# A change to a kernel

A Trainium2 kernel in Tile. Each change is traced through the code before it is run; then its result is given, and at the end why.

## The inputs

From the reference program:

~~~python
kernel_name = 'mk_perceiver_d2_seqx_r4_8e91da'
~~~

The reference program's inputs, by name, type and shape:

~~~text
x: float32 [32, 64, 256]
ctx_1024: float32 [32, 1601, 256]
mask_BxS2_ik0: int32 [32, 1601]
L0_xattn_wq: float32 [256, 256]
L0_xattn_bq: float32 [256]
L0_xattn_wk: float32 [256, 256]
L0_xattn_bk: float32 [256]
L0_xattn_wv: float32 [256, 256]
L0_xattn_bv: float32 [256]
L0_xattn_wo: float32 [256, 256]
L0_xattn_bo: float32 [256]
L0_attn_basis_q: float32 [32, 256]
L0_attn_phase_q: float32 [256, 32]
L0_attn_amp_q: float32 [256, 32]
L0_attn_basis_k: float32 [32, 256]
L0_attn_phase_k: float32 [256, 32]
L0_attn_amp_k: float32 [256, 32]
L0_attn_basis_v: float32 [32, 256]
L0_attn_phase_v: float32 [256, 32]
L0_attn_amp_v: float32 [256, 32]
L0_attn_basis_o: float32 [32, 256]
L0_attn_phase_o: float32 [256, 32]
L0_attn_amp_o: float32 [256, 32]
L0_ffn_Wg: float32 [256, 1]
L0_ffn_Wq: float32 [256, 256]
L0_ffn_Wk: float32 [256, 256]
L0_ffn_Wv: float32 [256, 256]
L0_ffn_Wo: float32 [256, 256]
L1_xattn_q_w: float32 [256, 256]
L1_xattn_q_b: float32 [256]
L1_xattn_k_w: float32 [256, 256]
L1_xattn_k_b: float32 [256]
L1_xattn_v_w: float32 [256, 256]
L1_xattn_v_b: float32 [256]
L1_attn_ln_gamma: float32 [256]
L1_attn_ln_beta: float32 [256]
L1_attn_w_qkv: float32 [256, 3072]
L1_attn_w_out: float32 [1024, 256]
L1_attn_log_temp: float32 [1]
L1_ffn_Wq: float32 [256, 512]
L1_ffn_bq: float32 [512]
L1_ffn_bn_gamma: float32 [64]
L1_ffn_bn_beta: float32 [64]
L1_ffn_sub_key0: float32 [32, 32]
L1_ffn_sub_key1: float32 [32, 32]
L1_ffn_expert_down: float32 [256, 256]
L1_ffn_expert_up: float32 [256, 256]
~~~

## The kernel

This version passes the check below. Parts that the changes do not touch are left out, as marked.

~~~python
import math
from contextlib import ExitStack
import concourse.bass as bass
import concourse.tile as tile
from concourse import bass_isa, mybir
from concourse._compat import with_exitstack
from concourse.masks import make_identity
F32 = mybir.dt.float32
F32R = mybir.dt.float32r
BF16 = mybir.dt.bfloat16
I32 = mybir.dt.int32
AF = mybir.ActivationFunctionType
ALU = mybir.AluOpType
AX = mybir.AxisListType
PSUM = bass.MemoryType.PSUM
DRAM = bass.MemoryType.DRAM
P = 128
NB, NQ, D = 32, 64, 256
NT = NB * NQ // P
# ... lines 20 to 26 left out
KG = 3 * P
# ... lines 28 to 31 left out
INNER = 1024
MAGIC = 12582912.0
NEG = -1.0e30
class Kernel:
    def __init__(self, ctx, tc, ins, out):
        self.tc, self.nc, self.ins, self.out = tc, tc.nc, ins, out
        self.flip = 0
        nc = self.nc
        self.const = ctx.enter_context(tc.tile_pool(name="const", bufs=1))
        self.X = self.const.tile([P, NT, D], F32, tag="X", name="X")
# ... lines 42 to 45 left out
        self.mhalf = self.const.tile([P, NT], F32, tag="mhalf", name="mhalf")
        nc.gpsimd.memset(self.mhalf, -0.5)
        self.sc = ctx.enter_context(tc.tile_pool(name="sa1_sc", bufs=1))
        keep = ctx.enter_context(tc.tile_pool(name="keep", bufs=1, space=DRAM))
        self.hd = keep.tile([P, NT, D], F32, tag="hd", name="hd")
        self.wid = keep.tile([2, P, 3 * INNER], BF16, tag="wid", name="wid")
        self.wod = keep.tile([P, 8, D], BF16, tag="wod", name="wod")
        self.mh = self.const.tile([P, NT], F32, tag="mh", name="mh")
    def evac(self, dst, src):
        self.flip ^= 1
        if self.flip:
            self.nc.scalar.copy(dst, src)
        else:
            self.nc.vector.tensor_copy(dst, src)
    def load_natural(self, dst, src):
        self.nc.sync.dma_start(dst, src.rearrange("(n p) m -> p n m", p=P))
    def load_cols(self, pool, src, n, name):
        t = pool.tile([P, n], F32, tag=name, name=name)
        with self.nc.allow_non_contiguous_dma(reason="a bias, once"):
            self.nc.sync.dma_start(t, src.rearrange("(n p) -> p n", p=P))
        return t
    def load_row(self, pool, src, n, name):
        t = pool.tile([P, n], F32, tag=name, name=name)
        self.nc.sync.dma_start(t, src.unsqueeze(0).to_broadcast([P, n]))
        return t
    def load_weight(self, pool, name):
        w = pool.tile([P, 2, D], F32, tag=name, name=name)
        self.load_natural(w, self.ins[name])
        return w
    def load_weight_T(self, pool, ps, name):
        raw = pool.tile([P, 2, D], F32, tag="wraw", name=f"raw_{name}", bufs=2)
        self.load_natural(raw, self.ins[name])
# ... lines 78 to 86 left out
    def inv_sqrt(self, pool, var, eps, name):
        nc = self.nc
        shape = list(var.shape)
        v = pool.tile(shape, F32, tag="isq_v", name=f"{name}_v")
        y = pool.tile(shape, F32, tag="isq_y", name=f"{name}_y")
        t = pool.tile(shape, F32, tag="isq_t", name=f"{name}_t")
# ... lines 93 to 100 left out
    def norm_stats(self, pool, src, name):
        nc = self.nc
        st = pool.tile([P, NT, 6], F32, tag="ln_st", name=f"{name}_st")
        mv = pool.tile([P, NT, 2], F32, tag="ln_mv", name=f"{name}_mv")
        for t in range(NT):
            nc.vector.bn_stats(st[:, t, :], src[:, t, :])
            nc.vector.bn_aggr(mv[:, t, :], st[:, t, :])
        return mv, self.inv_sqrt(pool, mv[:, :, 1], 1e-5, name)
    def layernorm_T(self, pool, ps, dst, name):
        nc = self.nc
        mv, rstd = self.norm_stats(pool, self.X, name)
        for g in range(4):
            xn = pool.tile([P, 4, D], F32, tag="ln_xn", name=f"{name}_xn{g}", bufs=2)
            for i in range(4):
                t = 4 * g + i
                nc.vector.tensor_scalar(
                    xn[:, i, :], self.X[:, t, :], mv[:, t, 0:1], rstd[:, t : t + 1],
                    ALU.subtract, ALU.mult,
                )
            for cc in range(2):
# ... lines 121 to 125 left out
                self.evac(dst[:, cc, g * 512 : (g + 1) * 512], tp)
    def project(self, ps, w, xT, col, n, name):
        t = ps.tile([P, 512], F32, tag="mm", name=name)
        for cc in range(2):
            self.nc.tensor.matmul(
                t[:, :n], w[:, cc, col : col + P], xT[:, cc, :], start=(cc == 0), stop=(cc == 1)
            )
        return t
    def rsqrt(self, pool, var, eps, name):
        nc = self.nc
        shape = list(var.shape)
        v = pool.tile(shape, F32, tag="rq_v", name=f"{name}_v")
        y = pool.tile(shape, F32, tag="rq_y", name=f"{name}_y")
        t = pool.tile(shape, F32, tag="rq_t", name=f"{name}_t")
        nc.gpsimd.tensor_scalar(v, var, eps, None, ALU.add)
        nc.gpsimd.tensor_tensor(y, v, self.mhalf[:, : shape[1]], ALU.pow)
# ... lines 142 to 146 left out
    def split_fp32r(self, pool, src, name, tag):
        nc = self.nc
        hi = pool.tile(list(src.shape), F32R, tag=f"{tag}_hi", name=f"{name}_hi")
        lo = pool.tile(list(src.shape), F32R, tag=f"{tag}_lo", name=f"{name}_lo")
        nc.vector.tensor_copy(hi, src)
        nc.vector.tensor_tensor(lo, src, hi.bitcast(F32), ALU.subtract)
        return hi, lo
    def cosine(self, pool, dst, ph, name, tags):
        nc = self.nc
        shape = list(ph.shape)
# ... lines 157 to 159 left out
        n = pool.tile(shape, F32, tag=tags[0], name=f"{name}_n")
        r = pool.tile(shape, F32, tag=tags[1], name=f"{name}_r")
# ... lines 162 to 168 left out
        nc.scalar.activation(dst, r, AF.Sin)
# ... lines 170 to 173 left out
    def load_x(self, t, n):
        xin = self.ins["x"].rearrange("b q d -> (b q) d").rearrange("(t p) d -> p t d", p=P)
        self.nc.sync.dma_start(self.X[:, t : t + n, :], xin[:, t : t + n, :])
    def biases(self, wp, n, which):
        b = self.WNAMES[n][3]
        got = []
        for x in which:
            full = self.ins[b % x if n else b + x]
            if x == "v":
                got.append(self.load_row(wp, full, D, f"b{x}{n}"))
            else:
                got.append(self.load_cols(wp, full, 2, f"b{x}{n}"))
        return got
    def stream_setup(self, wp, bg, bank):
        nc, ins = self.nc, self.ins
        self.wo = self.load_weight(wp, "L0_xattn_wo")
        self.bo = self.load_row(wp, ins["L0_xattn_bo"], D, "bo0")
# ... lines 191 to 196 left out
        ph = bg.tile([P, 2, 4 * NH], F32, tag="kz", name="ph")
        am = bg.tile([P, 2, 4 * NH], F32, tag="pT", name="am")
        bas = bg.tile([P, D], F32, tag="kT", name="bas")
        for i, x in enumerate("qkvo"):
            sl = slice(i * NH, (i + 1) * NH)
            self.load_natural(ph[:, :, sl], ins[f"L0_attn_phase_{x}"])
            self.load_natural(am[:, :, sl], ins[f"L0_attn_amp_{x}"])
            nc.sync.dma_start(bas[sl], ins[f"L0_attn_basis_{x}"])
            yield
        self.wff = [self.load_weight(wp, f"L0_ffn_W{x}") for x in "qkvo"]
        self.wg = self.load_cols(wp, ins["L0_ffn_Wg"].rearrange("n o -> (n o)"), 2, "wg")
        self.own = wp.tile([P, 8], F32, tag="own", name="own")
        nc.vector.tensor_reduce(
            self.own, self.ident.rearrange("p (h d) -> p h d", d=16), AX.X, ALU.add
# ... lines 211 to 258 left out
        for c0 in (0, half):
            n = min(half, NK - c0)
            mi = bg.tile([NB, half], I32, tag="kz", name=f"mi{c0}")
            nc.sync.dma_start(mi[:, :n], ins["mask_BxS2_ik0"][:, c0 : c0 + n])
            yield
            yield
            mf = bg.tile([NB, half], BF16, tag="pT", name=f"mf{c0}")
            nc.vector.tensor_scalar(mf[:, :n], mi[:, :n], 0.0, NEG, ALU.is_gt, ALU.mult)
            nc.sync.dma_start(self.rows[:, 0, c0 : c0 + n], mf[:, :n])
        yield
    def temperature(self):
        nc, sc = self.nc, self.sc
        lt = sc.tile([P, 1], F32, tag="lt", name="sa1_lt")
        nc.sync.dma_start(lt, self.ins["L1_attn_log_temp"].unsqueeze(0).to_broadcast([P, 1]))
        yield
        yield
        temp = self.exact_exp(sc, lt, "sa1_ex")
        yield
        tr = sc.tile([P, 1], F32, tag="tr", name="sa1_tr")
        tg = sc.tile([P, 1], F32, tag="tg", name="sa1_tg")
        nc.vector.tensor_scalar(temp, temp, 4096.0, None, ALU.mult)
        nc.vector.tensor_scalar(tr, temp, MAGIC, None, ALU.add)
        nc.vector.tensor_scalar(tr, tr, MAGIC, None, ALU.subtract)
        nc.vector.tensor_tensor(tg, tr, temp, ALU.is_gt)
        nc.vector.tensor_tensor(tr, tr, tg, ALU.subtract)
        nc.vector.tensor_scalar(temp, tr, 1.0 / 4096.0, None, ALU.mult)
        self.temp = temp
        yield
    def affine_grids(self, bg):
        nc = self.nc
        self.gb = []
        for i, x in enumerate(("gamma", "beta")):
            row = self.wo[:, i, :]
            nc.sync.dma_start(
                row, self.ins[f"L1_attn_ln_{x}"].unsqueeze(0).to_broadcast([P, D])
            )
            yield
            yield
            m = self.sc.tile([P, 1], F32, tag="gb_m", name=f"sa1_{x}_m")
# ... lines 298 to 304 stand in the diff
            self.gb.append(row)
            yield
# ... lines 307 to 332 stand in the diff
    def weight_grid(self, which, got):
        m = self.all_max(self.sc, got, f"{which}_am")
# ... lines 335 to 349 stand in the diff
            nc.sync.dma_start(dst, r)
# ... lines 351 to 357 stand in the diff
            mv = small.tile([P, 2, 2], F32, tag="mv", name=f"{name}_mv")
            nc.vector.bn_stats(st[:, 0, :], src)
            nc.vector.bn_aggr(mv[:, 0, :], st[:, 0, :])
            rstd = self.rsqrt(small, mv[:, 0:1, 1], 1e-5, name)
            yield
            nc.vector.tensor_scalar(h, src, mv[:, 0, 0:1], rstd, ALU.subtract, ALU.mult)
        nc.gpsimd.tensor_tensor(h, h, self.gb[0], ALU.mult)
        nc.gpsimd.tensor_tensor(h, h, self.gb[1], ALU.add)
        yield
        yield
        nc.vector.tensor_reduce(
            self.mh[:, t : t + 1], h, AX.X, ALU.max, apply_absolute_value=True
        )
        nc.sync.dma_start(self.hd[:, t, :], h)
        yield
    def stream(self):
        nc, tc, ins = self.nc, self.tc, self.ins
        with ExitStack() as ctx:
            def pool(tag, bufs=1, **kw):
                return ctx.enter_context(tc.tile_pool(name=f"st_{tag}", bufs=bufs, **kw))
            wp = pool("wp")
            dram = pool("dram", space=DRAM)
            inp = pool("in", 2)
            kq = pool("kq", 2)
            kp_ = pool("kst", 3)
            vp_ = pool("v", 2)
            pt = pool("pt", 3)
            small = pool("s", 4)
            work = pool("w", 2)
            bg = pool("bg", 1)
# ... lines 388 to 404 left out
            def normed(g, name):
                x = self.X[:, 2 * g : 2 * g + 2, :]
                st = small.tile([P, 2, 6], F32, tag="st", name=f"{name}_st{g}")
                mv = small.tile([P, 2, 2], F32, tag="mv", name=f"{name}_mv{g}")
# ... lines 409 to 411 left out
                rstd = self.rsqrt(small, mv[:, :, 1], 1e-5, f"{name}_rs{g}")
# ... lines 413 to 427 left out
                xT = bg.tile([P, 2, 2 * P], F32, tag="xT", name=f"{name}_xT{g}")
                nc.scalar.copy(xT, tp.rearrange("p (c n) -> p c n", c=2))
                yield
                return xT
            def project(dst, w, xT, name):
                t = bank(name).rearrange("p (c n) -> p c n", c=2)
                for oc in range(2):
                    for cc in range(2):
                        nc.tensor.matmul(
                            t[:, oc, :], w[:, cc, oc * P : (oc + 1) * P], xT[:, cc, :],
# ... lines 438 to 441 left out
            def queries(n, g):
                name = f"xa{n}"
                if g == 0 and n == 1:
                    self.load_natural(self.wq, ins[self.WNAMES[n][0]])
                xT = yield from normed(g, name)
                qp = project(None, self.wq, xT, f"{name}_qp{g}")
# ... lines 448 to 466 left out
                for s, part in enumerate(QPARTS):
                    nc.sync.dma_start(
                        q[16 * s : 16 * s + 16], qd[part].rearrange("(h d) n -> d h n", d=16)
                    )
                if n == 1:
                    nc.gpsimd.memset(q[96:97], 1.0)
                qsts[NG * n + g] = q
                yield
            def heads_out(raw, name, f=""):
                tp = bank(f"{name}_ot").rearrange("p (h d) -> p h d", d=32)
                for q4 in range(4):
                    nc.tensor.transpose(
                        tp[:, 4 * q4 : 4 * q4 + 4, :].rearrange("p h d -> p (h d)"),
                        raw[:, 2 * q4 : 2 * q4 + 2, :].rearrange("p b q -> p (b q)"), self.ident,
                    )
                rs = small.tile([P, 16], F32, tag="rs", name=f"{name}_rc")
                nc.vector.reciprocal(rs, tp[:, :, 16])
                o = bg.tile([P, 16, 16], F32, tag=f + "o", name=f"{name}_o")
                nc.vector.tensor_tensor(
                    o, tp[:, :, :16], rs.unsqueeze(2).to_broadcast([P, 16, 16]), ALU.mult
                )
                yield
                return o.rearrange("p h d -> p (h d)")
            def flipped(o, name, f=""):
                tp = bank(f"{name}_oT").rearrange("p (c n) -> p c n", n=P)
                for c in range(2):
                    nc.tensor.transpose(tp[:, c, :], o[:, c * P : (c + 1) * P], self.ident)
                oT = bg.tile([P, 2, P], F32, tag=f + "oT", name=f"{name}_oTs")
                nc.scalar.copy(oT, tp[:, :2, :])
                yield
                return oT
            def finish(n, t):
# ... lines 499 to 504 stand in the diff
                x = self.X[:, t, :]
                if n == 1:
                    nc.vector.tensor_tensor(x, x, o, ALU.add)
                    return
                yield
                oT = yield from flipped(o, name, "f")
                ao = bank(f"{name}_ao")
                for c in range(2):
                    nc.tensor.matmul(
                        ao[:, :D], oT[:, c, :], self.wo[:, c, :], start=(c == 0), stop=(c == 1)
                    )
                nc.vector.tensor_tensor(o, ao[:, :D], self.bo, ALU.add)
                nc.vector.tensor_tensor(x, x, o, ALU.add)
                yield
            def attention(g, name, qT, kT, mask, out):
                def own_keys(t, c):
                    kz = bg.tile([P, 2, 8, NQ], F32, tag="kz", name=f"{name}_kz{g}_{t}_{c}")
                    for b in range(2):
                        nc.gpsimd.tensor_tensor(
                            kz[:, b],
                            kT[:, c, (2 * t + b) * NQ : (2 * t + b + 1) * NQ]
                            .unsqueeze(1).to_broadcast([P, 8, NQ]),
                            self.own.unsqueeze(2).to_broadcast([P, 8, NQ]), ALU.mult,
                        )
                        yield
                    return kz
                for t in range(2):
                    e = bg.tile([P, 2, 8, NQ], F32, tag="e", name=f"{name}_e{g}_{t}")
                    kz = yield from own_keys(t, 0)
                    for c in range(2):
                        sp = bank(f"{name}_s{g}_{t}_{c}").rearrange("p (h k) -> p h k", k=NQ)
                        if mask is not None:
                            nc.tensor.matmul(
                                sp, self.blkb,
# ... lines 539 to 541 left out
                        for b in range(2):
                            n = 2 * t + b
                            nc.tensor.matmul(
                                sp[64 * b : 64 * b + 64], qT[:, c, n * NQ : (n + 1) * NQ],
                                kz[:, b].rearrange("p h k -> p (h k)"),
                                start=mask is None, stop=True,
                            )
                        mx = small.tile([P, 8], F32, tag="mx8", name=f"{name}_mx{g}_{t}_{c}")
                        nc.vector.tensor_reduce(mx, sp, AX.X, ALU.max)
                        nc.vector.tensor_tensor(
                            e[:, c], sp, mx.unsqueeze(2).to_broadcast([P, 8, NQ]), ALU.subtract
# ... lines 553 to 555 left out
                        if c == 0:
                            kz = yield from own_keys(t, 1)
                    yield
                    pT = bg.tile([P, 8, P], F32, tag="pT", name=f"{name}_pT{g}_{t}")
                    for c in range(2):
# ... lines 561 to 567 left out
                        nc.scalar.copy(pT[:, 4 * c : 4 * c + 4, :], tp)
                        yield
                    av = bank(f"{name}_av{g}_{t}").rearrange("p (s q) -> p s q", q=NQ)
                    for b in range(2):
                        for q4 in range(4):
                            for hh in range(4):
                                p, j = (4 * q4 + hh) // 2, hh % 2
                                r = slice(64 * j, 64 * j + 64)
                                nc.tensor.matmul(
                                    av[32 * hh : 32 * hh + 32, 2 * q4 + b, :],
                                    self.v2[r, 2 * t + b, p, :],
                                    pT[r, p, 64 * b : 64 * b + 64], start=True, stop=True,
                                )
                    raw = bg.tile([P, 8, NQ], F32, tag="kz", name=f"{name}_raw{g}_{t}")
                    nc.scalar.copy(raw, av)
                    yield
                    o = yield from heads_out(raw, f"{name}_{g}_{t}")
                    oT = yield from flipped(o, f"{name}_{g}_{t}")
                    yield from out(t, oT)
            def values(g, name, xT, w, cols):
                vp = bank(f"{name}_v{g}").rearrange("p (b n) -> p b n", n=P)
                nc_ = len(w)
                for b in range(4):
                    for j in range(2):
                        for cc in range(nc_):
                            nc.tensor.matmul(
                                vp[64 * j : 64 * j + 64, b, :],
                                xT[cc][:, b * NQ : (b + 1) * NQ],
# ... lines 596 to 601 left out
            def self0(g):
                xT = yield from normed(g, "sa0")
                rp = bank(f"sa0_rp{g}")
                for cc in range(2):
                    nc.tensor.matmul(
                        rp[: 3 * NH, : 2 * P], self.basT[:, cc, : 3 * NH], xT[:, cc, :],
# ... lines 608 to 632 left out
                def out(t, oT):
# ... lines 634 to 644 left out
                    x = self.X[:, 2 * g + t, :]
                    nc.vector.tensor_tensor(x, x, ao[:, :D], ALU.add)
                    yield
                yield from attention(g, "sa0", qT, kT, None, out)
            def ffn0(g):
                xT = yield from normed(g, "ff0")
                zp = bank(f"ff0_z{g}")
                for t in range(2):
                    for cc in range(2):
                        nc.tensor.matmul(
                            zp[:, t : t + 1], xT[:, cc, t * P : (t + 1) * P],
                            self.wg[:, cc : cc + 1], start=(cc == 0), stop=(cc == 1),
                        )
                def two(tag):
                    return small.tile([P, 2], F32, tag=f"ff_{tag}", name=f"ff0_{tag}{g}")
# ... lines 660 to 684 left out
                nc.vector.tensor_reduce(own, dg, AX.X, ALU.add)
# ... lines 686 to 692 left out
                nc.vector.tensor_reduce(rank, row, AX.X, ALU.add)
# ... lines 694 to 703 left out
                qp = project(None, self.wff[0], xT, f"ff0_qp{g}")
# ... lines 705 to 707 left out
                kp = project(None, self.wff[1], xT, f"ff0_kp{g}")
# ... lines 709 to 712 left out
                values(g, "ff0", [xT[:, 0, :], xT[:, 1, :]], [wv[:, 0, :], wv[:, 1, :]], None)
                yield
                def out(t, oT):
# ... lines 716 to 721 left out
                    x = self.X[:, 2 * g + t, :]
# ... lines 723 to 726 left out
                yield from attention(g, "ff0", qT, kT, mask, out)
            def load(b, g):
                c0, n = KEYGROUPS[g]
                raw = inp.tile([P, 2, KG], F32, tag="raw", name=f"raw{b}_{g}")
                nc.sync.dma_start(
                    raw[:, :, : n * P],
                    ins["ctx_1024"][b % NB, :, c0 * P : (c0 + n) * P].rearrange(
# ... lines 734 to 737 left out
            def split(b, g, raw):
                n = KEYGROUPS[g][1] * P
                hi = inp.tile([P, 2, KG], F32R, tag="chi", name=f"chi{b}_{g}")
                lo = inp.tile([P, 2, KG], F32R, tag="clo", name=f"clo{b}_{g}")
                nc.vector.tensor_copy(hi[:, :, :n], raw[:, :, :n])
                nc.gpsimd.tensor_tensor(
                    lo[:, :, :n], raw[:, :, :n], hi[:, :, :n].bitcast(F32), ALU.subtract
                )
                return hi, lo
            kds, vs, ksts = {}, {}, {}
            seq = [(b, g) for b in range(2 * NB) for g in range(len(KEYGROUPS))]
            def weight(n, x):
                raw = inp.tile([P, 2, D], F32, tag="raw", name=f"wraw{n}_{x}")
                self.load_natural(raw, ins[self.WNAMES[n][x]])
# ... lines 752 to 754 left out
            def projections():
                parts = {0: split(*seq[0], raws.pop(0))}
                wk = cut(wraw.pop(), 0, 1)
                wv = None
                raws[1] = load(*seq[1])
                wraw.append(weight(0, 2))
                for i, (b, g) in enumerate(seq):
# ... lines 762 to 764 left out
                    if b % NB == 0 and g == 0:
                        parts[i + 1] = split(*seq[i + 1], raws.pop(i + 1))
                        if b == 0:
                            wv = cut(wraw.pop(), 0, 2)
# ... lines 769 to 781 left out
                    if i + 1 < len(seq) and i + 1 in raws:
                        parts[i + 1] = split(*seq[i + 1], raws.pop(i + 1))
                    hi, lo = parts.pop(i)
# ... lines 785 to 787 left out
                    for oc in range(2):
# ... lines 789 to 791 left out
                        for cc in range(2):
                            for w, x in ((0, hi), (0, lo), (1, hi)):
# ... lines 794 to 814 left out
                    for i0 in range(0, n, 2):
                        two = min(2, n - i0)
                        vp = ps_m.tile([P, 2, D], F32, tag="mm", name=f"vp{b}_{g}_{i0}")
                        for i1 in range(two):
                            o = slice((i0 + i1) * P, (i0 + i1 + 1) * P)
                            j = 0
                            for cc in range(2):
                                for x, w in ((hi, 0), (hi, 1), (lo, 0)):
# ... lines 823 to 835 left out
            def fetch(u):
# ... lines 837 to 839 left out
                for s, part in enumerate(PARTS):
# ... lines 841 to 854 left out
            def maxima(u):
# ... lines 856 to 858 left out
                mx = small.tile([P, 2, 4], F32, tag="mx", name=f"mx{u}")
                for p in range(2):
                    for g, (k0, n) in enumerate(NATGROUPS):
                        sp = ps_n.tile([P, 512], F32, tag="sp", name=f"sp{u}_{p}_{g}")
                        for j in range(2):
                            nc.tensor.matmul(
                                sp[64 * j : 64 * j + 64, :n], q[:NR, h0 + 2 * p + j, tok],
                                k[:NR, 2 * p + j, k0 : k0 + n], start=True, stop=True,
                            )
                        nc.vector.tensor_reduce(mx[:, p, g : g + 1], sp[:, :n], AX.X, ALU.max)
                        yield
                neg = small.tile([P, 2], F32, tag="neg", name=f"neg{u}")
                mm = small.tile([P, 2, 3], BF16, tag="mm", name=f"mm{u}")
                nc.gpsimd.memset(mm[:, :, 0:1], 1.0)
                nc.vector.tensor_reduce(neg, mx, AX.X, ALU.max, negate=True)
# ... lines 874 to 887 left out
            def probabilities(u, i):
# ... lines 889 to 891 left out
                two = min(2, NCH - 2 * i)
                m = min(P, NK - 2 * i * P)
                sp = ps_t.tile([P, 2, 4, NQ], F32, tag="tp", name=f"tp{u}_{i}")
                for c in range(two):
                    k0 = (2 * i + c) * P
                    for h in range(4):
                        nc.tensor.matmul(
                            sp[:m, c, h, :], k[:NA, h, k0 : k0 + m], q[:NA, h0 + h, tok],
                            start=True, stop=True,
                        )
                e = pt.tile([P, 2, 4, NQ], F32, tag="e", name=f"e{u}_{i}")
                nc.scalar.activation(e[:m, :two], sp[:m, :two], AF.Exp)
                return e
            def weighted(u, i, e):
                b, q4 = divmod(u, 4)
                slot = 2 * q4 + b % 2
                v = vs[b]
                for c in range(2 * i, min(2 * i + 2, NCH)):
                    m = min(P, NK - c * P)
                    for h in range(4):
                        nc.tensor.matmul(
                            acc[32 * h : 32 * h + 17, slot, :], v[c][:m, 4 * q4 + h, :],
                            e[:m, c - 2 * i, h, :], start=(c == 0), stop=(c == NCH - 1),
                        )
            NU = 2 * NB * 4
            proj = projections()
            made = [0]
            def keys_values(target):
                while made[0] < target * PER_BATCH:
                    got = next(proj, None)
# ... lines 922 to 950 stand in the diff
                        groups.sort(key=lambda x: x[0])
                        current.append(groups.pop(0)[1])
                    if next(current[0], True) is None:
                        return
                    current.pop()
            raws = {0: load(*seq[0])}
            wraw = [weight(0, 1)]
            self.load_x(0, 2)
            self.wq = wp.tile([P, 2, D], F32, tag="wq", name="wq")
            self.load_natural(self.wq, ins[self.WNAMES[0][0]])
            self.bq, self.bk, self.bv = self.biases(wp, 0, "q"), self.biases(wp, 0, "k"), []
            ones = bg.tile([NB, NKP], BF16, tag="e", name="ones")
            nc.vector.memset(ones, 1.0)
            for i in range(2):
                nc.sync.dma_start(self.rows[:, 1 + i, :], ones)
            for t, n in ((2, 2), (4, 4), (8, 8)):
                self.load_x(t, n)
            steps = queries(0, 0)
            while made[0] < PER_BATCH:
                next(steps, None)
                made[0] += next(proj)
            for _ in steps:
                pass
            fetch(0)
            fetch(1)
            LEAD = 1.5
            keys_values(1.3)
            for _ in maxima(0):
                pass
            keys_values(LEAD)
            groups.append((15, self.stream_setup(wp, bg, bank)))
# ... lines 982 to 989 stand in the diff
                    fetch(u + 2)
                nat = maxima(u + 1) if u + 1 < NU else iter(())
                for i in range(4):
                    now = []
                    for j in range(2 * i, min(2 * i + 2, 7)):
                        if i < 3:
                            next(nat, None)
                        now.append((u, j, probabilities(u, j)))
                    for done in late:
                        weighted(*done)
                        if done[1] == 6 and done[0] % 8 == 7:
                            n, t = divmod(done[0] // 8, NT)
                            ends.append((n, t, finish(n, t)))
# ... lines 1003 to 1021 stand in the diff
        got = pool.tile([P, 1], F32, tag=name, name=name)
        nc.vector.tensor_reduce(part, cols, AX.X, ALU.max)
        nc.gpsimd.partition_all_reduce(got, part, P, bass_isa.ReduceOp.max)
        return got
    def grid(self, pool, m, name):
        nc = self.nc
        m2 = pool.tile([P, 1], F32, tag="gr_m", name=f"{name}_m")
        f = pool.tile([P, 1], F32, tag="gr_f", name=f"{name}_f")
        c = pool.tile([P, 1], F32, tag="gr_c", name=f"{name}_c")
        s = pool.tile([P, 1], F32, tag=f"{name}_s", name=f"{name}_s")
        inv = pool.tile([P, 1], F32, tag=f"{name}_i", name=f"{name}_i")
        nc.vector.tensor_scalar(m2, m, 1e-8, None, ALU.max)
        nc.vector.tensor_scalar(f, m2, 1.0 / 127.0, None, ALU.mult)
        nc.vector.tensor_scalar(f.bitcast(I32), f.bitcast(I32), 0x7F800000, None, ALU.bitwise_and)
        nc.vector.tensor_scalar(s, f, 0.5, None, ALU.mult)
        for _ in range(3):
            nc.vector.tensor_scalar(c, s, 127.0, m2, ALU.mult, ALU.is_lt)
            nc.vector.scalar_tensor_tensor(s, c, 1.0, s, ALU.add, ALU.mult)
        nc.vector.reciprocal(inv, s)
        return s, inv
    def times(self, pool, a, b, name):
        t = pool.tile([P, 1], F32, tag=name, name=name)
        self.nc.vector.tensor_tensor(t, a, b, ALU.mult)
        return t
    def below(self, pool, k, name):
        c = pool.tile([P, 1], F32, tag=name, name=name)
        self.nc.vector.tensor_scalar(c, k, 1.0, 0.5, ALU.min, ALU.mult)
        self.nc.vector.tensor_scalar(c, c, -0.5, None, ALU.add)
        return c
    def floor_ints(self, pool, dst, x, k, c, name):
        nc = self.nc
        t = pool.tile(list(x.shape), F32, tag="fi_t", name=f"{name}_t")
        nc.scalar.activation(t, x, AF.Identity, bias=c, scale=k)
        nc.vector.tensor_scalar(dst, t, MAGIC, MAGIC, ALU.add, ALU.subtract)
    def floor_to(self, pool, dst, x, factor, name):
        nc = self.nc
        shape = list(x.shape)
        t = pool.tile(shape, F32, tag="fl_t", name=f"{name}_t")
        r = pool.tile(shape, BF16, tag="fl_r", name=f"{name}_r")
        g = pool.tile(shape, BF16, tag="fl_g", name=f"{name}_g")
# ... lines 1062 to 1064 left out
        nc.gpsimd.tensor_tensor(dst, r, g, ALU.subtract)
    def round_to(self, pool, dst, x, factor, name):
        nc = self.nc
        t = pool.tile(list(x.shape), F32, tag="rd_t", name=f"{name}_t", bufs=2)
        nc.vector.tensor_scalar(t, x, factor, MAGIC, ALU.mult, ALU.add)
        nc.vector.tensor_scalar(dst, t, MAGIC, 127.0, ALU.subtract, ALU.min)
    def exact_exp(self, pool, x, name):
        nc = self.nc
        n = pool.tile([P, 1], F32, tag="ex_n", name=f"{name}_n")
        r = pool.tile([P, 1], F32, tag="ex_r", name=f"{name}_r")
        p = pool.tile([P, 1], F32, tag="ex_p", name=f"{name}_p")
        e = pool.tile([P, 1], I32, tag="ex_e", name=f"{name}_e")
        hi = 0.693359375
        nc.vector.tensor_scalar(n, x, 1.0 / math.log(2.0), MAGIC, ALU.mult, ALU.add)
        nc.vector.tensor_scalar(n, n, MAGIC, None, ALU.subtract)
        nc.vector.scalar_tensor_tensor(r, n, -hi, x, ALU.mult, ALU.add)
        nc.vector.scalar_tensor_tensor(r, n, hi - math.log(2.0), r, ALU.mult, ALU.add)
# ... lines 1082 to 1087 left out
    def l1_self(self):
        nc, tc, ins = self.nc, self.tc, self.ins
        INNER = 1024
        with ExitStack() as ctx:
            sc = self.sc
            temp = self.temp
            keep = ctx.enter_context(tc.tile_pool(name="sa1_keep", bufs=1))
            wout = keep.tile([P, 8, D], BF16, tag="wout", name="sa1_wout")
            v2 = keep.tile([P, NB, 512], BF16, tag="v2", name="sa1_v2")
            rz = keep.tile([P, NT, 2, 8], F32, tag="rz", name="sa1_rz")
# ... lines 1098 to 1100 left out
            with ExitStack() as qk:
                with ExitStack() as hw:
                    hwp = hw.enter_context(tc.tile_pool(name="sa1_hw", bufs=1, side="right"))
                    hT = hwp.tile([P, 2, NTOK], BF16, tag="hT", name="sa1_hT")
                    wi = hwp.tile([P, 2, 3 * INNER], BF16, tag="wi", name="sa1_wi")
# ... lines 1106 to 1109 left out
                    fl = hw.enter_context(tc.tile_pool(name="sa1_fl", bufs=3, side="right"))
# ... lines 1111 to 1122 left out
                    for oc in range(24):
                        for g in range(2):
                            t = qkv_T(oc, g, f"sa1_m{oc}_{g}")
                            nc.vector.tensor_reduce(
                                mx[:, oc * 2 + g : oc * 2 + g + 1], t, AX.XY, ALU.max,
# ... lines 1128 to 1134 left out
                    for oc in range(16):
                        for g in range(2):
                            t = qkv_T(oc, g, f"sa1_q{oc}_{g}")
                            dst = (qT if oc < 8 else kT)[:, oc % 8, g * 1024 : (g + 1) * 1024]
                            self.floor_ints(
                                fl, dst.rearrange("p (i n) -> p i n", i=2), t, k1, c1,
                                f"sa1_fq{oc}_{g}",
                            )
                    for b2 in range(NB // 2):
                        t = ps.tile([P, 2, 512], F32, tag="mm", name=f"sa1_v{b2}")
                        for i in range(2):
                            n = (2 * b2 + i) * NQ
                            for cc in range(2):
                                for x in range(2):
                                    nc.tensor.matmul(
                                        t[64 * x : 64 * x + 64, i, :], hT[:, cc, n : n + NQ],
                                        wi[:, cc, 2 * INNER :].rearrange(
# ... lines 1152 to 1159 left out
                e = ep.tile([P, NT, 2, 8, NQ], F32, tag="e", name="sa1_e")
                fl = qk.enter_context(tc.tile_pool(name="sa1_fl2", bufs=2))
# ... lines 1162 to 1174 left out
                mx = sc.tile([P, NT], F32, tag="mxd", name="sa1_mxd")
                for t in range(NT):
                    d = dots(t, f"sa1_dm{t}")
                    nc.vector.tensor_reduce(
                        mx[:, t : t + 1], d.rearrange("p j a k -> p (j a k)"), AX.X, ALU.max,
# ... lines 1180 to 1186 left out
                for t in range(NT):
# ... lines 1188 to 1198 left out
                    nc.vector.tensor_reduce(top, f, AX.X, ALU.max)
# ... lines 1200 to 1203 left out
                    nc.vector.tensor_reduce(
                        rz[:, t].rearrange("p j a -> p (j a)"), et, AX.X, ALU.add
# ... lines 1206 to 1210 left out
            fl = ctx.enter_context(tc.tile_pool(name="sa1_fl3", bufs=2))
            mx = sc.tile([P, NT], F32, tag="mxo", name="sa1_mxo")
            with tc.tile_pool(name="sa1_pst", bufs=2, space=PSUM) as ps_t, tc.tile_pool(
                name="sa1_pso", bufs=2, space=PSUM
            ) as ps_o:
                for t in range(NT):
# ... lines 1217 to 1255 left out
                    nc.vector.tensor_reduce(
                        mx[:, t : t + 1], ox.rearrange("p x m n -> p (x m n)"), AX.X, ALU.max,
# ... lines 1258 to 1268 left out
            fop = ctx.enter_context(tc.tile_pool(name="sa1_fo", bufs=1))
            fo = fop.tile([P, NT, D], F32, tag="fo", name="sa1_fo")
            mf = sc.tile([P, NT // 2], F32, tag="mxf", name="sa1_mxf")
            with tc.tile_pool(name="sa1_psf", bufs=4, space=PSUM) as ps:
                for t2 in range(NT // 2):
# ... lines 1274 to 1288 left out
                    nc.vector.tensor_reduce(
                        mf[:, t2 : t2 + 1], fp, AX.XY, ALU.max, apply_absolute_value=True
                    )
                    nc.scalar.copy(fo[:, 2 * t2 : 2 * t2 + 2, :], fp)
# ... lines 1293 to 1296 left out
            for g in range(4):
                f = fl.tile([P, 4, D], BF16, tag="ff", name=f"sa1_ff{g}")
                self.floor_to(fl, f, fo[:, 4 * g : 4 * g + 4, :], k4, f"sa1_fl{g}")
                x = self.X[:, 4 * g : 4 * g + 4, :]
                nc.vector.scalar_tensor_tensor(x, f, s_f, x, ALU.mult, ALU.add)
    def l1_grids(self, sc, hT, wi, wout):
        nc, tc = self.nc, self.tc
        with ExitStack() as ctx:
            pool = ctx.enter_context(tc.tile_pool(name="sa1_g", bufs=1))
            fl = ctx.enter_context(tc.tile_pool(name="sa1_gf", bufs=2))
            ps = ctx.enter_context(tc.tile_pool(name="sa1_gps", bufs=4, space=PSUM))
            h = pool.tile([P, NT, D], F32, tag="h", name="sa1_h")
            for i in range(2):
                nc.sync.dma_start(wi[:, i, :], self.wid[i])
            for t, n in ((0, 8), (8, 7), (15, 1)):
                nc.sync.dma_start(h[:, t : t + n, :], self.hd[:, t : t + n, :])
            nc.sync.dma_start(wout, self.wod)
            s_h, i_h = self.grid(sc, self.all_max(sc, self.mh, "sa1_mhm"), "sa1_gh")
            for g in range(8):
                hi = fl.tile([P, 2, D], BF16, tag="hi", name=f"sa1_hi{g}")
                self.floor_to(fl, hi, h[:, 2 * g : 2 * g + 2, :], i_h, f"sa1_fh{g}")
                for cc in range(2):
                    tp = ps.tile([P, 2, P], BF16, tag="tpb", name=f"sa1_ht{g}_{cc}")
                    for i in range(2):
                        nc.tensor.transpose(
                            tp[:, i, :], hi[:, i, cc * P : (cc + 1) * P], self.identb
# ... lines 1323 to 1327 left out
        return s_h, self.wscale["L1_attn_w_qkv"][0], self.wscale["L1_attn_w_out"][0]
    def l1_ffn(self):
        nc, tc, ins = self.nc, self.tc, self.ins
        NE, NKEY, PAD = 256, 32, 36
        SENT, HIT = -1.0e30, 1.0e30
        with ExitStack() as ctx:
# ... lines 1334 to 1336 left out
            G = one.tile([P, NT, NE], F32, tag="G", name="pk_G")
# ... lines 1338 to 1340 left out
            self.load_natural(up, ins["L1_ffn_expert_up"])
            n2 = one.tile([P, NT, 16], F32, tag="n2", name="pk_n2")
            nc.vector.tensor_reduce(
                grp, self.ident.rearrange("p (g k) -> p g k", g=4), AX.X, ALU.add
# ... lines 1345 to 1347 left out
            ) as ps:
                wq = pool.tile([P, 2, 512], F32, tag="wq", name="pk_wq")
                self.load_natural(wq, ins["L1_ffn_Wq"])
                bq = self.load_cols(pool, ins["L1_ffn_bq"], 4, "pk_bq")
                gam = pool.tile([P, 1], F32, tag="gam", name="pk_gam")
                bet = pool.tile([P, 1], F32, tag="bet", name="pk_bet")
                for i in range(2):
                    h = slice(64 * i, 64 * i + 64)
                    nc.sync.dma_start(gam[h], ins["L1_ffn_bn_gamma"].unsqueeze(1))
                    nc.sync.dma_start(bet[h], ins["L1_ffn_bn_beta"].unsqueeze(1))
                sk = pool.tile([P, NKEY], F32, tag="sk", name="pk_sk")
                for i in range(4):
                    nc.sync.dma_start(sk[32 * i : 32 * i + 32], ins[f"L1_ffn_sub_key{i % 2}"])
# ... lines 1361 to 1363 left out
                nc.vector.tensor_reduce(kn, sq, AX.X, ALU.add)
# ... lines 1365 to 1396 left out
                nc.vector.tensor_reduce(t1, mv[:, :, 0], AX.X, ALU.add)
# ... lines 1398 to 1404 left out
                nc.vector.tensor_reduce(t1, dm, AX.X, ALU.add)
# ... lines 1406 to 1432 left out
                for t in range(NT):
# ... lines 1434 to 1441 left out
            ps_s = ctx.enter_context(tc.tile_pool(name="pk_pss", bufs=2, space=PSUM))
            ps_t = ctx.enter_context(tc.tile_pool(name="pk_pst", bufs=2, space=PSUM))
            ps_o = ctx.enter_context(tc.tile_pool(name="pk_pso", bufs=2, space=PSUM))
            outv = self.out.rearrange("b q d -> (b q) d").rearrange("(t p) d -> t p d", p=P)
            for t in range(NT):
                sp = ps_s.tile([P, 16, NKEY], F32, tag="sp", name=f"pk_sp{t}")
                for c in range(4):
                    nc.tensor.matmul(
                        sp[:, 4 * c : 4 * c + 4, :].rearrange("p g k -> p (g k)"),
# ... lines 1451 to 1454 left out
                nc.vector.tensor_tensor(
                    s[:, :, :NKEY], sp, n2[:, t, :].unsqueeze(2).to_broadcast([P, 16, NKEY]),
# ... lines 1457 to 1471 left out
                nc.vector.tensor_reduce(z, w, AX.X, ALU.add)
# ... lines 1473 to 1483 left out
                nc.vector.tensor_reduce(
                    we, pr.rearrange("p h i k -> p (i k) h"), AX.X, ALU.add
                )
                rest = work.tile([P, 1], F32, tag="rest", name=f"pk_rest{t}")
                nc.vector.tensor_reduce(
                    rest, w.rearrange("p (h s) k -> p h s k", s=2)[:, :, 0, 8:], AX.XY, ALU.add
# ... lines 1490 to 1503 left out
                nc.vector.tensor_tensor(y, op[:, :D], self.X[:, t, :], ALU.add)
# ... lines 1505 to 1510 left out
def kernel_body(ctx: ExitStack, tc: tile.TileContext, ins: dict, out: bass.AP):
    Kernel(ctx, tc, ins, out).run()
def kernel(**inputs):
    import numpy as np
    import concourse.bacc as bacc
    from concourse.bass_utils import run_bass_kernel_spmd
    nc = bacc.Bacc("TRN2", target_bir_lowering=False, num_devices=1)
    arrays, ins = {}, {}
    for name, value in inputs.items():
# ... lines 1520 to 1522 left out
        elif name in ("L1_xattn_q_w", "L1_xattn_k_w", "L1_xattn_v_w"):
# ... lines 1524 to 1526 left out
        ins[name] = nc.dram_tensor(
            f"in_{name}_dram", a.shape, mybir.dt.from_np(a.dtype), kind="ExternalInput"
        ).ap()
    out = nc.dram_tensor("out_0_dram", (NB, NQ, D), F32, kind="ExternalOutput").ap()
    with tile.TileContext(nc) as tc:
        kernel_body(tc, ins, out)
    r = run_bass_kernel_spmd(nc, [arrays], core_ids=[0])
    return r.results[0]["out_0_dram"]
~~~

## The check

Each version is built for the chip and then run in the instruction-level simulator with its race detector on. The run must end, and the outputs must be finite and agree with the reference within bounds. A version can fail by a data race, a semaphore race, a deadlock, NaN or inf, wrong values, a read of memory that it has not written, or a refusal by the build. The simulator fills memory that was never written with NaN and refuses most reads of bytes that still belong to an earlier tile. Tile gives a tile its slot at its first write; tiles of one tag take their slots in the order in which the code first writes them, while other ready work may be reordered; a deadlock over slots is found when the kernel is built. The race detector takes semaphore waits and drains, with what follows from them, as order. Queue order serves between TensorE's matmuls and transposes, except in the row-tile case below; on another engine it does not order a compute instruction's write after an earlier compute instruction's read, whatever the distance. It also counts as data races, when nothing orders them, two engines on one PSUM bank and 32-partition quadrant, reads included; two matmuls from different row tiles of one tiling mode into one bank and quadrant; and two Pool instructions in which different Q7 cores both read or both write the same 16 partitions, the cores being counted from each operand's start partition. A wait on an engine's compute instruction covers its earlier compute instructions. Most reads of SBUF or PSUM bytes last written under another tensor's name are refused, padding included.

## Change 1, to the kernel above

~~~diff
--- before.py
+++ after.py
@@ -298,7 +298,7 @@
             nc.vector.tensor_reduce(m, row, AX.X, ALU.max, apply_absolute_value=True)
             s, inv = self.grid(self.sc, m, "sa1_gb")
             yield
-            t = bg.tile([P, D], F32, tag="xT", name=f"sa1_{x}_t")
+            t = bg.tile([P, D], F32, tag="sp", name=f"sa1_{x}_t")
             nc.vector.tensor_scalar(t, row, inv, MAGIC, ALU.mult, ALU.add)
             nc.vector.tensor_scalar(t, t, MAGIC, 127.0, ALU.subtract, ALU.min)
             nc.vector.tensor_scalar(row, t, s, None, ALU.mult)
@@ -307,26 +307,25 @@
     def weight_pieces(self, which):
         if which == "L1_attn_w_qkv":
             return [
-                (self.ins[which][i * P : (i + 1) * P, c : c + 768], self.wid[i, :, c : c + 768])
-                for i in range(2) for c in range(0, 3 * INNER, 768)
+                (self.ins[which][i * P : (i + 1) * P, c : c + 256], self.wid[i, :, c : c + 256])
+                for i in range(2) for c in range(0, 3 * INNER, 256)
             ]
         return [
             (
-                self.ins[which][i * P : (i + 2) * P, :].rearrange("(n p) m -> p n m", p=P),
-                self.wod[:, i : i + 2, :],
+                self.ins[which][i * P : (i + 1) * P, :], self.wod[:, i, :]
             )
-            for i in range(0, 8, 2)
+            for i in range(8)
         ]
-    def weight_max(self, bg, which, lo, hi, got):
-        nc = self.nc
-        for i, (src, _) in enumerate(self.weight_pieces(which)[lo:hi]):
+    def weight_max(self, bg, which, got):
+        nc = self.nc
+        for i, (src, _) in enumerate(self.weight_pieces(which)):
             shape = [P] + list(src.shape)[1:]
-            w = bg.tile(shape, F32, tag=("kz", "pT")[i % 2], name=f"{which}_a{lo + i}")
+            w = bg.tile(shape, F32, tag="sp", name=f"{which}_a{i}")
             nc.sync.dma_start(w, src)
             yield
             yield
             nc.vector.tensor_reduce(
-                got[:, lo + i : lo + i + 1], w, AX.XY if len(shape) == 3 else AX.X, ALU.max,
+                got[:, i : i + 1], w, AX.X, ALU.max,
                 apply_absolute_value=True,
             )
         yield
@@ -335,15 +334,15 @@
         yield
         self.wscale[which] = self.grid(self.sc, m, f"{which}_g")
         yield
-    def weight_round(self, bg, which, lo, hi):
-        nc = self.nc
-        for i, (src, dst) in enumerate(self.weight_pieces(which)[lo:hi]):
+    def weight_round(self, bg, which):
+        nc = self.nc
+        for i, (src, dst) in enumerate(self.weight_pieces(which)):
             shape = [P] + list(src.shape)[1:]
-            w = bg.tile(shape, F32, tag=("kz", "pT")[i % 2], name=f"{which}_b{lo + i}")
+            w = bg.tile(shape, F32, tag="sp", name=f"{which}_b{i}")
             nc.sync.dma_start(w, src)
             yield
             yield
-            r = bg.tile(shape, BF16, tag="e", name=f"{which}_r{lo + i}")
+            r = bg.tile(shape, BF16, tag="spr", name=f"{which}_r{i}")
             nc.gpsimd.tensor_scalar(w, w, self.wscale[which][1], MAGIC, ALU.mult, ALU.add)
             yield
             nc.vector.tensor_scalar(r, w, MAGIC, 127.0, ALU.subtract, ALU.min)
@@ -351,7 +350,7 @@
         yield
     def twice_normed(self, small, bg, t):
         nc = self.nc
-        h = bg.tile([P, D], F32, tag="pT", name=f"sa1_h{t}")
+        h = bg.tile([P, D], F32, tag="sp", name=f"sa1_h{t}")
         for i, src in enumerate((self.X[:, t, :], h)):
             name = f"sa1_n{i}_{t}"
             st = small.tile([P, 2, 6], F32, tag="st", name=f"{name}_st")
@@ -499,6 +498,7 @@
                 name = f"xa{n}_{t}"
                 raw = bg.tile([P, 8, NQ], F32, tag="fraw", name=f"{name}_raw")
                 nc.scalar.copy(raw, acc)
+                yield
                 yield
                 o = yield from heads_out(raw, name, "f")
                 nc.vector.tensor_tensor(o, o, self.bv[n], ALU.add)
@@ -922,29 +922,28 @@
                     if got is None:
                         return
                     made[0] += got
-            ends, groups, current = [], [], []
-            def finish_step():
-                while ends:
-                    n, t, steps = ends[0]
-                    if next(steps, True) is None:
-                        return
-                    ends.pop(0)
-                    if n == 1:
-                        groups.append((NU, self.twice_normed(small, bg, t)))
-                    elif t % 2 == 1:
-                        g = t // 2
-                        groups.append((128 + 16 * g - 2, self0(g)))
-                        groups.append((128 + 16 * g - 1, ffn0(g)))
+            ends, spare, groups, current = [], [], [], []
             def prepare():
-                for which, n in (("L1_attn_w_qkv", 8), ("L1_attn_w_out", 4)):
+                yield from self.affine_grids(bg)
+                for which, n in (("L1_attn_w_qkv", 24), ("L1_attn_w_out", 8)):
                     got = self.sc.tile([P, n], F32, tag=f"wm{n}", name=f"{which}_m")
-                    for i in range(0, n, 4):
-                        groups.append((NU - 60, self.weight_max(bg, which, i, i + 4, got)))
-                    groups.append((NU - 59, self.weight_grid(which, got)))
-                    for i in range(0, n, 4):
-                        groups.append((NU - 58, self.weight_round(bg, which, i, i + 4)))
-                groups.append((NU - 80, self.affine_grids(bg)))
-                groups.append((NU - 50, self.temperature()))
+                    yield from self.weight_max(bg, which, got)
+                    yield from self.weight_grid(which, got)
+                    yield from self.weight_round(bg, which)
+                yield from self.temperature()
+            def end_step():
+                for queue in (ends, spare):
+                    while queue:
+                        n, t, steps = queue[0]
+                        if next(steps, True) is None:
+                            return
+                        queue.pop(0)
+                        if n == 1:
+                            spare.append((2, t, self.twice_normed(small, bg, t)))
+                        elif n == 0 and t % 2 == 1:
+                            g = t // 2
+                            groups.append((128 + 16 * g - 2, self0(g)))
+                            groups.append((128 + 16 * g - 1, ffn0(g)))
             def group_step():
                 while current or groups:
                     if not current:
@@ -982,8 +981,8 @@
             late = []
             for u in range(NU):
                 b, q4 = divmod(u, 4)
-                if u == 140:
-                    prepare()
+                if u == 132:
+                    spare.append((2, 0, prepare()))
                 if u % 16 == 1 and u + 15 < NU:
                     groups.append((u + 15, queries(*divmod((u + 15) // 16, NG))))
                 if 2 <= u + 2 < NU and u + 2 not in ksts:
@@ -1003,19 +1002,17 @@
                             next(ends[-1][2])
                     late = now
                     next(nat, None)
-                    if ends:
-                        finish_step()
-                    else:
-                        group_step()
+                    group_step()
                     keys_values(LEAD + (4 * u + i + 1) / 16.0)
+                    end_step()
                 for _ in nat:
                     pass
             for done in late:
                 weighted(*done)
-            for _ in finish(1, NT - 1):
-                pass
-            for _ in self.twice_normed(small, bg, NT - 1):
-                pass
+            ends.append((1, NT - 1, finish(1, NT - 1)))
+            while ends or spare:
+                end_step()
+            assert not groups and not current
     def all_max(self, pool, cols, name):
         nc = self.nc
         part = pool.tile([P, 1], F32, tag="am_part", name=f"{name}_part")
~~~

### Trace

1. The diff, in order.
 - `affine_grids`: `t` ([P, 256] F32) moves from bg tag `xT` to `sp`.
 - `weight_pieces`: qkv pieces go from 768 to 256 columns; w_out pieces go from two row blocks to one.
 - `weight_max` / `weight_round`: the `lo, hi` arguments go; `w` moves from `kz`/`pT` to `sp`, `r` from `e` to `spr`; the reduction is always AX.X.
 - `twice_normed`: `h` moves from `pT` to `sp`.
 - `finish`: one more `yield` after the copy of `acc`.
 - Scheduling: `finish_step` becomes `end_step` with a second FIFO, `spare`; `prepare` becomes one generator; it starts at u == 132, not 140.
 - Main loop: `group_step()` now runs on every i, and `end_step()` follows `keys_values`. The tail drains `ends` and `spare`, then asserts that `groups` and `current` are empty.

2. Piece indices. For qkv, `range(0, 3072, 256)` gives 12 starts for each of two i, so 24 pieces. The first is `wid[0, :, 0:256]`, piece 13 is `wid[1, :, 256:512]`, and the last is `wid[1, :, 2816:3072]`. `prepare` passes n = 24, so `got` is [P, 24] and every column is written before `all_max` reads it. For w_out, i = 0..7 and source rows 128i..128i+127 go to `wod[:, i, :]`. The former `(n p) m -> p n m` put row n·128+p at [p, n], which is the same placement. Every source is two-dimensional, so AX.X covers it completely. All 24 and 8 destinations are covered, and `wid` and `wod` have no hole when `l1_grids` loads them.

3. Could tag `sp`, with one slot in bg, deadlock? Its users are `affine_grids`, `weight_max`, `weight_round` and `twice_normed`, all reached only through `spare`. `end_step` advances `queue[0]` and pops it only when exhausted, so two of these generators never interleave. Inside `weight_max`, piece 0 is loaded and reduced after two yields, and only then is piece 1 loaded. In `weight_round`, `w` is last read by the subtract that writes `r`, before the next `w`. `r` is last read by `nc.sync.dma_start(dst, r)`. In `twice_normed`, `h` is last read by the reduction and the DMA to `hd`. Each release depends only on instructions earlier in program order. No cycle arises.

4. The sc tags (`gb_m`, `gr_*`, `wm24`, `wm8`, the all_max tags) have one slot each. The same FIFO serializes them. `wscale[which]` comes from a grid with its own name per weight, so the two scales keep separate `_s` and `_i` tiles. `weight_grid` follows `weight_max` through `yield from`, and rounding follows the grid.

5. `affine_grids` overwrites `self.wo`. Is the projection weight still needed? `finish(0, t)` reads it. For t = 15 the unit is 127; its j = 6 is retired as `late` at u = 128, i = 0, where the generator is appended and stepped once. The printed yields number about seven, and there are four `end_step` calls per u, so it ends near u = 130. `prepare` enters at 132. Independently, `end_step` returns while `ends[0]` yields, so `spare` cannot overtake it. Could a hidden line of `self0` or `ffn0` read `wo`? In the passing code the key for `affine_grids` was 176 and `self0(4)` had key 190, so those groups already ran after the overwrite. Tile orders the DMA after the earlier matmul reads.

6. Is `gb` ready for `twice_normed`? The first finish(1, 0) is appended at u = 136 and its follow-up joins `spare` behind `prepare`. FIFO order makes both grid rows exist first. `temperature` also finishes before l1_self, because the tail loop drains `spare`.

7. Could the assert fire? Second-pass queries have key 128+16g, against 126+16g and 127+16g for `self0` and `ffn0`. The last addition is at u = 225 with key 240 (241+15 = 256 is excluded). Its q must exist for unit 240, and all other remaining groups sort before it. `group_step` now has four calls per u without pauses for `ends`, and the preparation steps have left the queue, so groups finish no later than before. From unit 240 to 255 there are 64 calls to pop the exhausted generator. The assert holds.

8. Does faster group progress break an order? `queries(1, 0)` reloads `wq` but is appended at u = 113 with key 128, after `queries(0, 7)` with key 112. `ffn0(g)` is appended when finish(0, 2g+1) is exhausted, well before `queries(1, g)`, and sorts before it. X is therefore updated in the right order.

9. Interleaving on shared small tags: `twice_normed` holds `mv` and `rstd` over one yield, and a finish may stretch that to about nine loop steps. Groups in that span allocate `mv` perhaps twice, and `small` has four slots. `finish` keeps its own `fraw`, `fo` and `foT`; the extra yield only delays the read of `fraw`. `acc` is copied before that yield, by the immediate `next(ends[-1][2])`. No PSUM bank changes hands.

10. The tail: finish(1, 15) has no immediate `next`, but nothing writes `acc` after the last `weighted`. Exhaustion appends `twice_normed` 15, the loop continues through `spare`, and entries with n = 2 are popped without a follow-up. It terminates with `hd` and `mh` column 15 written.

11. Operands: gpsimd still works only on SBUF tiles, and the BF16 `r` holds integers of magnitude at most 127. Space: bg gains 1024 B for `sp` and 512 B for `spr`, while sc gains a few dozen bytes. The old tags `kz`, `pT` and `e` remain in use by attention and `xT` by `normed`, so nothing is returned. The total cannot be formed from the printed lines.

12. Forecast: no fault is reached. The riskiest new access is the overwrite of `self.wo` from u = 132, closed by `for queue in (ends, spare)` with its early return. The residual risk is the extra 1.5 KiB in SBUF. A pass is expected.

Verdict before the run: it passes the check (chance of passing: 79 in 100).

### Result

The version passed the check.

## Why change 1 passed

A near version deadlocked:

~~~text
DeadlockException: Deadlock detected!
Tile xa1_0_raw_36925 (needed by I-36926, InstTensorCopy from kernel.py::501) is waiting for a slot of tag 'fraw' of pool 'st_bg' (bufs=1); all of that tag's slots are held by L1_attn_w_qkv_a3_36831.
If the tiles on a line above must be live at the same time, raise bufs= for their tag or give some of them another tag.
  line 1529, in kernel: with tile.TileContext(nc) as tc:
~~~

From that version to this one (the hunks that bear on the fault; 4 others are left out):

~~~diff
--- before.py
+++ after.py
@@ -322,10 +321,10 @@
         for i, (src, _) in enumerate(self.weight_pieces(which)):
             shape = [P] + list(src.shape)[1:]
-            w = bg.tile(shape, F32, tag="fraw", name=f"{which}_a{i}")
+            w = bg.tile(shape, F32, tag="sp", name=f"{which}_a{i}")
             nc.sync.dma_start(w, src)
             yield
             yield
             nc.vector.tensor_reduce(
-                got[:, i : i + 1], w, AX.XY if len(shape) == 3 else AX.X, ALU.max,
+                got[:, i : i + 1], w, AX.X, ALU.max,
                 apply_absolute_value=True,
             )
@@ -340,9 +339,9 @@
         for i, (src, dst) in enumerate(self.weight_pieces(which)):
             shape = [P] + list(src.shape)[1:]
-            w = bg.tile(shape, F32, tag="fraw", name=f"{which}_b{i}")
+            w = bg.tile(shape, F32, tag="sp", name=f"{which}_b{i}")
             nc.sync.dma_start(w, src)
             yield
             yield
-            r = bg.tile(shape, BF16, tag="fo", name=f"{which}_r{i}")
+            r = bg.tile(shape, BF16, tag="spr", name=f"{which}_r{i}")
             nc.gpsimd.tensor_scalar(w, w, self.wscale[which][1], MAGIC, ALU.mult, ALU.add)
             yield
~~~

The riskiest place was the meeting of the new `spare` queue with `finish`. `end_step` keeps two spare generators apart, but the main loop itself calls `next(ends[-1][2])`, so `raw` is written while `prepare` is suspended.

Recounted: `prepare` enters at u == 132 and gets 16 steps through u == 135. Eight go to `affine_grids` and two to each weight piece, so piece 3 is loaded and its `tensor_reduce` not yet traced when u == 136 retires the last work of unit 135 and starts `finish(1, 0)`.

In the near version piece 3 sat in tag `fraw`, one slot. The message names exactly this pair: `xa1_0_raw` waits for a slot held by `L1_attn_w_qkv_a3`. The last read of that piece stands later in the code than the waiting copy. Which further dependence keeps that read back is not printed, likely the order of work behind the copy.

Here `w = bg.tile(shape, F32, tag="sp", ...)` gives the piece its own slot, and `spr` does the same for `r`. Users of `sp` are serialized by the `return` in `end_step`. The deciding rule comes from the message and the stated slot behaviour: tiles held across a yield must not share a one-slot tag with code that can run there when their last read is kept back behind that code's waiting write.

On a chip. No chip run of this version is shown, and a pass in the simulator leaves that open.

The trace in hindsight. The forecast was right; steps 3 and 9 decided it: serialized `sp` users, and `finish` keeping "its own `fraw`, `fo` and `foT`".

Step 5 is false in "about seven": `finish(0, t)` has six yields, and finish(0, 15) is exhausted at u = 129. Step 9 is false in "about nine loop steps": `finish(1, t)` has three yields, one taken by the immediate `next`, so two end steps are lost.

In step 5, "those groups already ran after the overwrite" is a guess from sort keys; `self0(4)` is queued at u = 81, when finish(0, 9) is exhausted. Steps 5, 7 and 11 lean on left-out lines. The result settles the space doubt, the assert and the `wo` doubt within the check.

To carry over. When work written as generators is re-queued, find every place that advances another generator, and check that no one-slot tag held across a yield is first written there. Count the steps to see which tile is live at that moment.
